# A change to a kernel

A Trainium2 kernel in raw Bass. Each change is traced through the code before it is run; then its result is given, and at the end why.

## The inputs

From the reference program:

~~~python
kernel_name = 'mk_decoder_preln_d1_seqx_r4_d9ed11'
~~~

The reference program's inputs, by name, type and shape:

~~~text
x: float32 [64, 128, 256]
ctx_1024: float32 [64, 128, 256]
L0_attn_qkv_w: float32 [256, 768]
L0_attn_qkv_b: float32 [768]
L0_attn_rq_w: float32 [256, 64]
L0_attn_rq_b: float32 [64]
L0_attn_rkv_w: float32 [256, 128]
L0_attn_rkv_b: float32 [128]
L0_attn_rout_w: float32 [64, 256]
L0_attn_rout_b: float32 [256]
L0_attn_out_w: float32 [256, 256]
L0_attn_out_b: float32 [256]
L0_attn_gl_w: float32 [16, 1]
L0_attn_gr_w: float32 [16, 1]
L0_xattn_Wq: float32 [256, 256]
L0_xattn_bq: float32 [256]
L0_xattn_Wk: float32 [256, 256]
L0_xattn_bk: float32 [256]
L0_xattn_Wv: float32 [256, 256]
L0_xattn_bv: float32 [256]
L0_xattn_gamma: float32 [256]
L0_xattn_beta: float32 [256]
L0_ffn_slot_init: float32 [64, 256]
L0_ffn_slot_scale: float32 [64, 1]
L0_ffn_w1: float32 [128, 512]
L0_ffn_b1: float32 [128]
L0_ffn_w2: float32 [64, 128]
L0_ffn_b2: float32 [64]
L0_ffn_gru_wih: float32 [768, 256]
L0_ffn_gru_whh: float32 [768, 256]
L0_ffn_gru_bih: float32 [768]
L0_ffn_gru_bhh: float32 [768]
L0_ffn_wv: float32 [256, 256]
L0_ffn_bv: float32 [256]
L0_ffn_wo: float32 [256, 256]
L0_ffn_bo: float32 [256]
L0_ffn_tau: float32 [1]
~~~

## The kernel

This version passes the check below. Parts that the changes do not touch are left out, as marked.

~~~python
from contextlib import ExitStack
import concourse.bass as bass
from concourse import mybir
F32 = mybir.dt.float32
BF16 = mybir.dt.bfloat16
ALU = mybir.AluOpType
ACT = mybir.ActivationFunctionType
AX = mybir.AxisListType
B, S, D = 64, 128, 256
C = D // 128
H, HD = 16, 16
LH, LAT = 4, S // 2
HW = 32
ONE = HD + 1
VW = H * (HD + 1)
NPAIR = B // 2
PT = 2 * S
# ... lines 18 to 38 left out
    def count(self, per, k):
        return self.i * (self.by * per) + (self.off * per + k)
    def turn(self, per, k):
        return self.i * (self.by // 2 * per) + (self.off // 2 * per + k)
def wait(eng, sem, value):
    if isinstance(value, int) and value <= 0:
        return
    eng.wait_ge(sem, value)
# ... lines 47 to 54 left out
def decoder(nc, a, out):
    with ExitStack() as ctx:
# ... lines 57 to 61 left out
        bank = [score_banks[:, b, :] for b in range(4)]
        side_banks = ctx.enter_context(nc.psum_tensor("side_banks", [128, 4, 512], F32))
# ... lines 64 to 112 left out
class CrossWeights:
    def __init__(self, nc, scope, sem):
# ... lines 115 to 119 left out
        self.w_v = sb("w_v_b", [128, C, D])
        self.b_v = sb("b_v_b", [128, D])
# ... lines 122 to 133 left out
def local_attention(nc, scope, sem, a, score_banks, side_banks, x_sb, ident, ident_bf, cross):
# ... lines 135 to 139 left out
    RV = LH * HD
# ... lines 141 to 144 left out
    w_v = sb("w_v", [128, C, VW + RV])
    b_v = sb("b_v", [128, VW + RV])
# ... lines 147 to 204 left out
    k_bank, q_bank, av_bank, back_bank = (side_banks[:, b, :] for b in range(4))
    v_bank, xT_bank, maxT_bank = (k_bank, q_bank), k_bank, av_bank
    lat_bank, latT_bank, lo_bank = av_bank, back_bank, (av_bank, back_bank)
    two_banks = side_banks[:, 0:2, :]
    mixT_bank, out_bank = back_bank, back_bank
# ... lines 210 to 220 left out
    q_filled, q_ready, k_filled, k_ready = s("q_filled"), s("q_ready"), s("k_filled"), s("k_ready")
    v_filled, v_ready = s("v_filled"), s("v_ready")
# ... lines 223 to 242 left out
    with nc.Block() as block:
        @block.sync
        def _(sp):
# ... lines 246 to 271 left out
            sp.dma_start(w_rout[HD:HD + 1, 0:D], a["attn_rout_b"].unsqueeze(0)).then_inc(out_loaded, 16)
# ... lines 273 to 280 left out
            sp.dma_start(cross.w_v[:], a["xattn_v_w"]).then_inc(cross_loaded, 16)
            for tile, src in ((cross.b_v, a["xattn_v_b"]), (cross.gamma, a["xattn_gamma"]), (cross.beta, a["xattn_beta"])):
# ... lines 283 to 289 left out
        def _(pe):
            def transpose_x(at):
                pe.wait_ge(xn_ready, at.count(1, 1))
                wait(pe, v_ready, at.count(2, -1))
                for tt in range(2):
                    for c in range(C):
                        mm = pe.transpose(xT_bank[:, c * PT + tt * S:c * PT + tt * S + S],
# ... lines 297 to 303 left out
            def project_k(at, e):
# ... lines 305 to 310 left out
                project(k_bank, e, 2).then_inc(k_filled, 1)
            def project_q(at, e):
                project(q_bank, e, 0).then_inc(q_filled, 1)
            def project_lat(at):
# ... lines 315 to 318 left out
                for c in range(C):
                    for tt in range(2):
                        half = slice(HALF * tt, HALF * tt + HALF)
                        pe.matmul(lat_bank[half, 256:384], w_lat[:, c, 0:HALF], xn_t[:, c, S * tt:S * tt + S],
# ... lines 323 to 328 left out
                for c in range(C):
                    mm = pe.matmul(lat_bank[:, 448:512], pooled[:, c, :], w_v[:, c, VW:],
                                   start=(c == 0), stop=(c == C - 1), skip_group_check=True)
                mm.then_inc(lat_filled, 1)
            def project_v(at, tt):
# ... lines 334 to 338 left out
                else:
                    pe.wait_ge(q_ready, at.count(1, 1))
                for c in range(C):
                    mm = pe.matmul(v_bank[tt][:, 0:VW], xn_t[:, c, S * tt:S * tt + S], w_v[:, c, 0:VW],
                                   start=(c == 0), stop=(c == C - 1), skip_group_check=True)
                mm.then_inc(v_filled, 1)
            def lat_scores(at):
# ... lines 346 to 348 left out
                pe.wait_ge(v_ready, at.count(2, 2))
# ... lines 350 to 362 left out
            def lat_values(at):
                pe.wait_ge(lT_ready, at.count(1, 1))
                pe.wait_ge(lat_ready, at.count(3, 3))
                pe.wait_ge(maxT_ready, at.count(2, 2))
                pe.sem_inc(pe_turn, 1)
                for tt in range(2):
                    half = slice(LAT * tt, LAT * tt + LAT)
                    for h in range(LH):
                        mm = pe.matmul(lo_bank[tt][HW * h:HW * h + HW, 0:128], rv_heads[at.par][half, h, :],
                                       lat_t[half, h, :], start=True, stop=True, skip_group_check=True)
                mm.then_inc(lo_filled, 1)
# ... lines 374 to 390 left out
            def scores(at, tt):
                if tt == 0:
                    pe.wait_ge(q_ready, at.count(1, 1))
# ... lines 394 to 404 left out
                for keys in range(2):
                    for e in range(2):
                        for i in range(4):
                            blocks = near_far(half(e), i)[:, :, 64:192].rearrange("p s (l k) -> p s l k", l=2)
                            pe.matmul(blocks[:, :, :, 32 * keys:32 * keys + 32], mask_to[group(i), keys, :],
                                      mask[group(i), keys, :, :].unsqueeze(1).to_broadcast([32, 2, 2, 32]),
                                      start=(keys == 0), stop=False, skip_group_check=True)
                for late in range(2):
                    for e in range(2):
                        for i in range(4):
                            mm = pe.matmul(near_far(half(e), i)[:, :, 128 * (1 - late):128 * (1 - late) + 64 * (1 + late)],
                                           q_f[at.par][group(i), e, S * tt + 64 * late:S * tt + 64 * late + 64],
                                           k_z[at.par][group(i), e, :, S * tt:S * tt + 64 * (1 + late)],
                                           start=False, stop=True, skip_group_check=True)
                mm.then_inc(sc_filled, 1)
            def max_transpose(at, tt):
# ... lines 421 to 427 left out
                pe.transpose(maxT_bank[:].bitcast(BF16)[:, 0:128], max_part[:, tt, :], ident_bf[:]).then_inc(maxT_filled, 1)
            def scores_t(at, tt):
# ... lines 430 to 433 left out
                toks = slice(S * tt, S * tt + S)
# ... lines 435 to 446 left out
            def values(at, tt):
                if tt == 0:
                    pe.wait_ge(v_ready, at.count(2, 2))
# ... lines 450 to 452 left out
                for h in range(H):
# ... lines 454 to 457 left out
                    mm = pe.matmul(av_bank[HW * j:HW * j + HW, 128 * g:128 * g + 128], v_heads[at.par][:, tt, h, :],
                                   probs_t[tt][:, 4 * g + slot_j, :], start=True, stop=True, skip_group_check=True)
                mm.then_inc(av_filled, 1)
            def back(at, tt):
# ... lines 462 to 466 left out
                for g in range(4):
                    mm = pe.transpose(back_bank[:, 128 * g:128 * g + 128], av_t[tt][:, g, :], ident[:])
# ... lines 469 to 484 left out
            def step(at):
                prev, old, following = at.back(), at.back(2), at.back(-1)
                if prev.real:
                    scores(prev, 0)
                if old.real:
                    back(old, 0)
                    remote_out(old)
                    values(old, 1)
                if prev.real:
                    scores(prev, 1)
                    max_transpose(prev, 0)
                if at.real:
                    project_k(at, 0)
                    project_k(at, 1)
                if old.real:
                    back(old, 1)
                if at.real:
                    project_q(at, 0)
                if prev.real:
                    scores_t(prev, 0)
                if at.real:
                    project_lat(at)
                    project_q(at, 1)
                if prev.real:
                    lat_transpose(prev)
                    max_transpose(prev, 1)
# ... lines 511 to 519 stand in the diff
                    transpose_x(following)
                if prev.real:
                    values(prev, 0)
                if old.real:
                    mix_transpose(old)
                if at.real:
                    lat_scores(at)
                if old.real:
                    project_out(old)
            pe.wait_ge(ident_made, 2)
            transpose_x(At(0, 0))
            pairs(pe, step, TAIL, ahead=1)
        @block.scalar
        def _(act):
            def copy_xn(at):
                act.wait_ge(xnT_filled, at.count(1, 1))
                wait(act, v_filled, at.count(2, 0))
                nc.scalar.activation(xn_t[:].rearrange("p c t -> p (c t)"), xT_bank[:],
                                     ACT.Copy).then_inc(xnT_ready, 1)
            def evac_k(at):
                act.wait_ge(k_filled, at.count(2, 2))
                wait(act, sct_filled, at.count(2, -2))
                if at.off == 0:
                    act.wait_ge(bias_made, 1)
                for half in range(2):
                    for e in range(2):
                        ins = nc.scalar.activation(k_z[at.par][:, e, half, :], k_bank[:, e * PT:e * PT + PT], ACT.Identity,
# ... lines 547 to 549 left out
            def evac_q(at):
                act.wait_ge(q_filled, at.count(2, 2))
                wait(act, sct_filled, at.count(2, -2))
                for e in range(2):
                    ins = nc.scalar.activation(q_f[at.par][:, e, :], q_bank[:, e * PT:e * PT + PT], ACT.Identity,
                                               bias=b_qk[:, e:e + 1])
                ins.then_inc(q_ready, 1)
# ... lines 557 to 561 left out
            def copy_lat_t(at):
                act.wait_ge(lT_filled, at.count(1, 1))
                wait(act, lo_filled, at.count(1, 0))
                nc.scalar.activation(lat_t[:].rearrange("p h t -> p (h t)"), latT_bank[:], ACT.Copy).then_inc(lT_ready, 1)
# ... lines 566 to 575 left out
            def copy_max(at, tt):
                act.wait_ge(maxT_filled, at.count(2, tt + 1))
                wait(act, sct_filled, at.count(2, tt - 1))
                nc.scalar.activation(max_t[:, tt, :], maxT_bank[:].bitcast(BF16)[:, 0:128],
# ... lines 580 to 586 left out
            def evac_av(at, tt):
                act.wait_ge(av_filled, at.count(2, tt + 1))
                wait(act, back_filled, at.count(2, tt - 1))
                nc.scalar.activation(av_t[tt][:].rearrange("p g t -> p (g t)"), av_bank[:],
# ... lines 591 to 596 left out
                act.wait_ge(mixT_filled, at.count(1, 1))
                wait(act, out_filled, at.count(1, 0))
                nc.scalar.activation(mix_t[:].rearrange("p t c n -> p (t c n)"), mixT_bank[:],
                                     ACT.Copy).then_inc(mixT_ready, 1)
            def by_group(w):
                return w[:].rearrange("p c g (hh d) -> p (c g) hh d", d=HD)
            def by_dim(w):
                return w[:].rearrange("p c g (d hh) -> p (c g) hh d", d=HD)
            def step(at):
                prev, old, following = at.back(), at.back(2), at.back(-1)
                if prev.real:
                    exp_lat(prev)
                if old.real:
                    copy_remote(old)
                    evac_av(old, 1)
                if prev.real:
                    copy_max(prev, 0)
                if at.real:
                    evac_k(at)
                if prev.real:
                    exp(prev, 0)
                if old.real:
# ... lines 619 to 628 stand in the diff
                if following.real:
                    copy_xn(following)
                if prev.real:
                    evac_av(prev, 0)
                if old.real:
                    copy_mix(old)
            copy_xn(At(0, 0))
            act.wait_ge(lat_loaded, 16)
            nc.scalar.activation(w_lat[:, :, HALF:], w_lat[:, :, HALF:], ACT.Copy, scale=0.5).then_inc(weights_made, 1)
            act.wait_ge(v_loaded, 16)
            nc.scalar.activation(w_v[:, :, VW:], raw_v[:, :, D:], ACT.Copy, scale=0.5).then_inc(weights_made, 1)
            nc.scalar.activation(w_v[:, :, 0:VW].rearrange("p c (h n) -> p c h n", n=HD + 1)[:, :, :, 0:HD],
                                 raw_v[:, :, 0:D].rearrange("p c (h n) -> p c h n", n=HD), ACT.Copy).then_inc(weights_made, 1)
            pairs(act, step, TAIL, ahead=1)
            act.wait_ge(cross_loaded, CROSS_LOADED)
            nc.scalar.activation(by_group(cross.w_qk), by_dim(raw_cross), ACT.Copy).then_inc(cross_made, 1)
            act.wait_ge(cross_made, 2)
        @block.vector
        def _(dve):
            def x_rows(at, tt):
                return x_sb[:, bass.ds(at.row + tt, 1), :].rearrange("p s d -> p (s d)")
            def x_pair(at):
# ... lines 651 to 672 left out
            def evac_lat(at):
# ... lines 674 to 676 left out
                nc.vector.scalar_tensor_tensor(rk_z[:], lat_bank[:, 384:448].unsqueeze(1).to_broadcast([128, LH, LAT]),
                                               b_lat[:, 1:2], head_rows[:].unsqueeze(2).to_broadcast([128, LH, LAT]),
                                               ALU.add, ALU.mult).then_inc(lat_ready, 1)
                wait(dve, lo_filled, at.count(1, -1))
                nc.vector.tensor_tensor(rv_heads[at.par][:, :, 0:HD], heads(lat_bank[:, 448:512], HD),
                                        heads(b_v[:, VW:], HD), ALU.add).then_inc(lat_ready, 1)
            def bias_v(at, tt):
                dve.wait_ge(v_filled, at.count(2, tt + 1))
                wait(dve, av_filled, at.count(2, -2))
                nc.vector.tensor_tensor(v_heads[at.par][:, tt, :, 0:HD + 1], heads(v_bank[tt][:, 0:VW], HD + 1),
                                        heads(b_v[:, 0:VW], HD + 1), ALU.add).then_inc(v_ready, 1)
            def lat_center(at):
                dve.wait_ge(ls_filled, at.count(1, 1))
                nc.vector.tensor_tensor(lat_masked[:].rearrange("p h t l -> p t h l"),
                                        two_banks[:, :, 0:LH * LAT].rearrange("p t (h l) -> p t h l", l=LAT),
                                        mask_lat[:].unsqueeze(1).to_broadcast([128, 2, LH, LAT]), ALU.add).then_inc(ls_step, 1)
# ... lines 693 to 697 left out
                nc.vector.tensor_tensor(lat_s[:].rearrange("p h t l -> p (h t) l"),
                                        lat_masked[:].rearrange("p h t l -> p (h t) l"),
                                        lat_max[:].rearrange("p h t -> p (h t)").unsqueeze(2)
                                        .to_broadcast([128, 2 * LH, LAT]), ALU.subtract).then_inc(ls_step, 1)
            def lat_norm(at):
# ... lines 703 to 709 left out
                nc.vector.scalar_tensor_tensor(lat_w[:].rearrange("p h t l -> p (h t) l"),
                                               lat_p[:].rearrange("p h t l -> p (h t) l"), lat_rows[:, 0:1],
                                               lat_inv[:].rearrange("p h t -> p (h t)").unsqueeze(2)
                                               .to_broadcast([128, 2 * LH, LAT]),
# ... lines 714 to 729 left out
            def normalise(at, tt):
                dve.wait_ge(back_filled, at.count(2, tt + 1))
                src = heads(back_bank[:], HW)
# ... lines 733 to 738 left out
                nc.vector.tensor_tensor(heads(attn[:, tt, :], HD), src[:, :, 0:HD],
                                        inv[:, tt, :].unsqueeze(2).to_broadcast([128, H, HD]),
# ... lines 741 to 755 left out
            def gate_columns():
                dve.wait_ge(v_loaded, 16)
                nc.vector.tensor_copy(heads(b_v[:, 0:VW], HD + 1)[:, :, 0:HD], heads(raw_bv[:, 0:D], HD)).then_inc(gates_step, 1)
                nc.vector.tensor_copy(b_v[:, VW:], raw_bv[:, D:]).then_inc(gates_step, 1)
                products = gate_terms[:].rearrange("p c (h n) -> p c h n", n=HD)
                by_l = gate_l[:].unsqueeze(1).unsqueeze(1)
                nc.vector.tensor_tensor(products[:, 0:2], raw_v[:, :, 0:D].rearrange("p c (h n) -> p c h n", n=HD),
                                        by_l.to_broadcast([128, 2, H, HD]), ALU.mult)
                nc.vector.tensor_tensor(products[:, 2:3], raw_bv[:, 0:D].rearrange("p (h n) -> p h n", n=HD).unsqueeze(1),
                                        by_l.to_broadcast([128, 1, H, HD]), ALU.mult).then_inc(made_terms, 1)
                dve.wait_ge(made_terms, 1)
                nc.vector.tensor_reduce(w_v[:, :, 0:VW].rearrange("p c (h n) -> p c h n", n=HD + 1)[:, :, :, HD],
                                        products[:, 0:2], AX.X, ALU.add).then_inc(gates_step, 1)
                nc.vector.tensor_reduce(heads(b_v[:, 0:VW], HD + 1)[:, :, HD], products[:, 2], AX.X,
                                        ALU.add).then_inc(gates_step, 1)
                dve.wait_ge(gates_step, 4)
            def remote_columns():
                dve.wait_ge(out_loaded, OUT_LOADED)
                nc.vector.tensor_tensor(heads(gate_terms[:, 3, :], HD), heads(w_rout[:, 0:D], HD),
                                        gate_r[:].unsqueeze(1).to_broadcast([128, H, HD]), ALU.mult).then_inc(gates_step, 1)
                dve.wait_ge(gates_step, 5)
                nc.vector.tensor_reduce(w_rout[:, D:], heads(gate_terms[:, 3, :], HD), AX.X, ALU.add).then_inc(gates_step, 1)
            def step(at):
                prev, old = at.back(), at.back(2)
                following, second = at.back(-1), at.back(-2)
# ... lines 781 to 794 left out
                if following.real:
                    x_scale(following)
                if old.real:
                    gate_value(old)
                if at.real:
                    bias_v(at, 0)
# ... lines 801 to 803 left out
                if at.real:
                    bias_v(at, 1)
                if second.real:
                    x_moments()
                if following.real:
                    pool_tokens(following)
# ... lines 810 to 838 left out
            nc.vector.tensor_tensor(b_k[:], b_qk[:, 2:4].unsqueeze(1).to_broadcast([128, 2, 2]),
                                    cross.row_half[:].unsqueeze(2).to_broadcast([128, 2, 2]), ALU.mult).then_inc(bias_made, 1)
# ... lines 841 to 846 left out
            nc.vector.tensor_copy(cross.slot_rows[:], cross.row_slot[:].unsqueeze(2).to_broadcast([128, 4, 128])).then_inc(zeroed, 1)
# ... lines 848 to 851 left out
            nc.vector.tensor_copy(mask_to[:, 1, 0:32], cross.diagonal[:, 0:1].to_broadcast([128, 32])).then_inc(zeroed, 1)
            nc.vector.tensor_copy(mask_to[:, 1, 32:64], cross.diagonal[:]).then_inc(zeroed, 1)
            nc.vector.tensor_copy(cross.mask_to[:, 1, 0:32], cross.diagonal[:, 31:32].to_broadcast([128, 32])).then_inc(zeroed, 1)
# ... lines 855 to 866 left out
            nc.vector.tensor_tensor(cross.b_k[:], cross.b_qk[:, 2:4].unsqueeze(1).to_broadcast([128, 2, 2]),
                                    cross.row_half[:].unsqueeze(2).to_broadcast([128, 2, 2]), ALU.mult).then_inc(cross_made, 1)
            dve.wait_ge(cross_made, 2)
        @block.gpsimd
        def _(pool):
# ... lines 872 to 885 left out
            def bias_x(at):
# ... lines 887 to 889 left out
                nc.gpsimd.tensor_tensor(x_bias[:], x_pair(at), b_out[:].unsqueeze(1).to_broadcast([128, 2, D]),
# ... lines 891 to 896 left out
            def mix(at):
                pool.wait_ge(mix_step, at.count(2, 1))
                pool.wait_ge(gate_ready, at.count(1, 1))
                nc.gpsimd.tensor_tensor(gated[:].rearrange("p t (h n) -> p (t h) n", n=HD),
                                        less[:].rearrange("p t (h n) -> p (t h) n", n=HD),
                                        gate[:].rearrange("p t h -> p (t h)").unsqueeze(2)
                                        .to_broadcast([128, 2 * H, HD]), ALU.mult).then_inc(mix_step, 1)
# ... lines 904 to 959 left out
def cross_attention(nc, scope, sem, a, score_banks, bank, x_sb, ident, ident_bf, cross, slot_weights):
# ... lines 961 to 969 left out
    out_stats = sb("out_stats", [128, 2, 6])
    out_moments = sb("out_moments", [128, 2, 2])
    out_var_eps = sb("out_var_eps", [128, 2])
    out_rstd = sb("out_rstd", [128, 2])
    xn = sb("xn", [128, 2, D])
    xn_t = sb("xn_t", [128, C, PT])
    ctx_t = sb("ctx_t", [128, C, PT])
    q_f = [sb(f"q_f{i}", [128, 2, PT]) for i in range(2)]
    k_z = [sb(f"k_z{i}", [128, 2, 2, PT]) for i in range(2)]
    v_raw = sb("v_raw", [128, 2, D])
    v_heads = [sb(f"v_heads{i}", [128, 2, H, HW]) for i in range(2)]
    q_tok = [sb(f"q_tok{i}", [128, 2, D]) for i in range(2)]
    neg_max = sb("neg_max", [128, 2, H])
    max_part = sb("max_part", [128, 2, 128], BF16)
    max_t = sb("max_t", [128, 2, 128], BF16)
    probs_t = [sb(f"probs_t{i}", [128, H, 128]) for i in range(2)]
    av_t = [sb(f"av_t{i}", [128, 4, 128]) for i in range(2)]
    sums = sb("sums", [128, 2, H])
    inv = sb("inv", [128, 2, H])
    attn = sb("attn", [128, 2, D])
    summed = sb("summed", [128, 2, D])
    normed = sb("normed", [128, 2, D])
# ... lines 992 to 998 stand in the diff
    ln_step, ln_eps, ln_scaled, xn_ready = s("ln_step"), s("ln_eps"), s("ln_scaled"), s("xn_ready")
    xnT_filled, xnT_ready, ctxT_filled, ctxT_ready = s("xnT_filled"), s("xnT_ready"), s("ctxT_filled"), s("ctxT_ready")
    q_filled, q_ready, k_filled, k_ready = s("q_filled"), s("q_ready"), s("k_filled"), s("k_ready")
    v_filled, v_ready, v_relu = s("v_filled"), s("v_ready"), s("v_relu")
    qT_filled, qT_ready = s("qT_filled"), s("qT_ready")
    sc_filled, max_done, max_step = s("sc_filled"), s("max_done"), s("max_step")
    maxT_filled, maxT_ready = s("maxT_filled"), s("maxT_ready")
    sct_filled, exp_done, masked = s("sct_filled"), s("exp_done"), s("masked")
    av_filled, av_ready, back_filled = s("av_filled"), s("av_ready"), s("back_filled")
    sum_step, attn_ready, sum_ready = s("sum_step"), s("attn_ready"), s("sum_ready")
    norm_step, norm_eps, norm_scaled, norm_ready = s("norm_step"), s("norm_eps"), s("norm_scaled"), s("norm_ready")
    shift_step, x_done = s("shift_step"), s("x_done")
    pool_turn, pe_turn = cross.pool_turn, cross.pe_turn
    source = a["ctx"].rearrange("s p d -> p s d")
    TAIL = 3
    def more(at):
        return not isinstance(at.i, int) or at.off + 1 < NPAIR
    with nc.Block() as block:
        @block.sync
        def _(sp):
            def load(at):
                wait(sp, ctxT_filled, at.count(1, -1))
                wait(sp, ctx_loaded[at.par], at.turn(16, 0))
                sp.dma_start(ctx_in[at.par][:], source[:, bass.ds(at.row, 2), :]).then_inc(ctx_loaded[at.par], 16)
            def step(at):
                if at.back(-2).real:
                    load(at.back(-2))
            load(At(0, 0))
            load(At(0, 1))
            slot_weights.load(sp)
            pairs(sp, step, TAIL, ahead=1)
            sp.wait_ge(slot_weights.loaded, slot_weights.all_loaded)
        @block.tensor
# ... lines 1032 to 1038 stand in the diff
                                          xn[:, tt, 128 * c:128 * c + 128], ident[:])
# ... lines 1040 to 1046 stand in the diff
                                          ctx_in[at.par][:, tt, 128 * c:128 * c + 128], ident[:])
                mm.then_inc(ctxT_filled, 1)
            def project(dst, e, first, src):
                for c in range(C):
                    mm = pe.matmul(dst[:, e * PT:e * PT + PT], cross.w_qk[:, c, first + e, :], src[:, c, :],
                                   start=(c == 0), stop=(c == C - 1), skip_group_check=True)
                return mm
            def project_k(at, e):
                if e == 0:
                    pe.wait_ge(ctxT_ready, at.count(1, 1))
                project(k_bank, e, 2, ctx_t).then_inc(k_filled, 1)
            def project_q(at, e):
                if e == 0:
                    pe.wait_ge(xnT_ready, at.count(1, 1))
                project(q_bank, e, 0, xn_t).then_inc(q_filled, 1)
# ... lines 1062 to 1069 stand in the diff
                pe.wait_ge(q_ready, at.count(1, 1))
                wait(pe, attn_ready, at.count(2, -2))
                for tt in range(2):
                    for e in range(2):
                        mm = pe.transpose(qT_bank[:, D * tt + 128 * e:D * tt + 128 * e + 128],
                                          q_f[at.par][:, e, S * tt:S * tt + S], ident[:])
                mm.then_inc(qT_filled, 1)
            def group(i):
                return slice(32 * i, 32 * i + 32)
            def half(i):
                return slice(64 * i, 64 * i + 64)
            def near_far(rows, i):
                return score_banks[rows, i, 0:384].rearrange("p (s k) -> p s k", s=2)
            def slot(i, j):
                return score_banks[:, i, 128 * j:128 * j + 128]
            def scores(at, tt):
                if tt == 0:
                    pe.wait_ge(q_ready, at.count(1, 1))
                    pe.wait_ge(k_ready, at.count(1, 1))
                else:
                    pe.wait_ge(max_done, at.count(2, 1))
                    pe.sem_inc(pe_turn, 1)
                if tt == 0:
                    wait(pe, exp_done, at.count(2, 0))
                    pe.sem_inc(pe_turn, 1)
                for keys in range(2):
                    for e in range(2):
                        for i in range(4):
                            blocks = near_far(half(e), i)[:, :, 64:192].rearrange("p s (l k) -> p s l k", l=2)
                            pe.matmul(blocks[:, :, :, 32 * keys:32 * keys + 32], cross.mask_to[group(i), keys, :],
                                      cross.mask[group(i), keys, :, :].unsqueeze(1).to_broadcast([32, 2, 2, 32]),
                                      start=(keys == 0), stop=False, skip_group_check=True)
                for late in range(2):
                    for e in range(2):
                        for i in range(4):
                            mm = pe.matmul(near_far(half(e), i)[:, :, 128 * (1 - late):128 * (1 - late) + 64 * (1 + late)],
                                           q_f[at.par][group(i), e, S * tt + 64 * late:S * tt + 64 * late + 64],
                                           k_z[at.par][group(i), e, :, S * tt:S * tt + 64 * (1 + late)],
                                           start=False, stop=True, skip_group_check=True)
                mm.then_inc(sc_filled, 1)
            def max_transpose(at, tt):
# ... lines 1111 to 1115 left out
                pe.transpose(maxT_bank[:].bitcast(BF16)[:, 0:128], max_part[:, tt, :], ident_bf[:]).then_inc(maxT_filled, 1)
            def scores_t(at, tt):
# ... lines 1118 to 1121 left out
                toks = slice(S * tt, S * tt + S)
# ... lines 1123 to 1134 left out
            def values(at, tt):
                if tt == 0:
                    pe.wait_ge(v_relu, at.count(1, 1))
# ... lines 1138 to 1140 left out
                for h in range(H):
# ... lines 1142 to 1145 left out
                    mm = pe.matmul(av_bank[HW * j:HW * j + HW, 128 * g:128 * g + 128], v_heads[at.par][:, tt, h, :],
                                   probs_t[tt][:, 4 * g + slot_j, :], start=True, stop=True, skip_group_check=True)
                mm.then_inc(av_filled, 1)
            def back(at, tt):
# ... lines 1150 to 1154 left out
                for g in range(4):
                    mm = pe.transpose(back_bank[:, 128 * g:128 * g + 128], av_t[tt][:, g, :], ident[:])
                mm.then_inc(back_filled, 1)
            def step(at):
                prev, old, following = at.back(), at.back(2), at.back(-1)
# ... lines 1160 to 1162 left out
                    back(old, 0)
                if at.real:
                    project_k(at, 0)
                if old.real:
                    values(old, 1)
                if prev.real:
                    scores(prev, 1)
                    max_transpose(prev, 0)
                if old.real:
                    back(old, 1)
                if at.real:
                    project_k(at, 1)
                    project_q(at, 0)
                if prev.real:
                    scores_t(prev, 0)
                if at.real:
                    project_q(at, 1)
                    project_v(at, 0)
                if prev.real:
                    max_transpose(prev, 1)
                    scores_t(prev, 1)
                if at.real:
# ... lines 1185 to 1192 stand in the diff
            transpose_ctx(At(0, 0))
            transpose_x(At(0, 0))
            pairs(pe, step, TAIL, ahead=1)
        @block.scalar
        def _(act):
            def copy_xn(at):
                act.wait_ge(xnT_filled, at.count(1, 1))
                wait(act, q_filled, at.count(2, 0))
                nc.scalar.activation(xn_t[:].rearrange("p c t -> p (c t)"), xT_bank[:],
                                     ACT.Copy).then_inc(xnT_ready, 1)
            def copy_ctx(at):
                act.wait_ge(ctxT_filled, at.count(1, 1))
                wait(act, v_filled, at.count(2, 0))
                nc.scalar.activation(ctx_t[:].rearrange("p c t -> p (c t)"), ctxT_bank[:],
                                     ACT.Copy).then_inc(ctxT_ready, 1)
            def evac_k(at):
                act.wait_ge(k_filled, at.count(2, 2))
                wait(act, sct_filled, at.count(2, -2))
                for half in range(2):
                    for e in range(2):
                        ins = nc.scalar.activation(k_z[at.par][:, e, half, :], k_bank[:, e * PT:e * PT + PT], ACT.Relu,
                                                   bias=cross.b_k[:, half, e:e + 1],
                                                   scale=cross.row_half[:, half:half + 1])
                ins.then_inc(k_ready, 1)
            def evac_q(at):
                act.wait_ge(q_filled, at.count(2, 2))
                wait(act, sct_filled, at.count(2, -2))
                for e in range(2):
                    ins = nc.scalar.activation(q_f[at.par][:, e, :], q_bank[:, e * PT:e * PT + PT], ACT.Relu,
# ... lines 1222 to 1228 stand in the diff
            def copy_q_tok(at):
                act.wait_ge(qT_filled, at.count(1, 1))
                wait(act, sum_ready, at.count(1, -1))
                for tt in range(2):
                    ins = nc.scalar.activation(
                        q_tok[at.par][:, tt, :].rearrange("p (r e n) -> p e r n", e=2, n=HD),
                        qT_bank[:, D * tt:D * tt + D].rearrange("p (e r n) -> p e r n", e=2, n=HD), ACT.Copy)
                ins.then_inc(qT_ready, 1)
            def copy_max(at, tt):
                act.wait_ge(maxT_filled, at.count(2, tt + 1))
                wait(act, sct_filled, at.count(2, tt - 1))
                nc.scalar.activation(max_t[:, tt, :], maxT_bank[:].bitcast(BF16)[:, 0:128],
                                     ACT.Copy).then_inc(maxT_ready, 1)
            def exp(at, tt):
                act.wait_ge(sct_filled, at.count(2, tt + 1))
                wait(act, av_filled, at.count(2, tt - 1))
                nc.scalar.activation(probs_t[tt][:].rearrange("p h q -> p (h q)"),
                                     score_banks[:].rearrange("p b n -> p (b n)"), ACT.Exp,
                                     scale=SCALE).then_inc(exp_done, 1)
            def evac_av(at, tt):
                act.wait_ge(av_filled, at.count(2, tt + 1))
                wait(act, back_filled, at.count(2, tt - 1))
                nc.scalar.activation(av_t[tt][:].rearrange("p g t -> p (g t)"), av_bank[:],
                                     ACT.Copy).then_inc(av_ready, 1)
            def step(at):
                prev, old, following = at.back(), at.back(2), at.back(-1)
                if old.real:
                    evac_av(old, 1)
                if prev.real:
                    copy_max(prev, 0)
                if at.real:
                    evac_k(at)
                if prev.real:
                    exp(prev, 0)
                    copy_max(prev, 1)
                if at.real:
                    evac_q(at)
                if prev.real:
                    exp(prev, 1)
                if at.real:
# ... lines 1269 to 1276 stand in the diff
            copy_xn(At(0, 0))
            pairs(act, step, TAIL, ahead=1)
        @block.vector
        def _(dve):
            def x_rows(at, tt):
                return x_sb[:, bass.ds(at.row + tt, 1), :].rearrange("p s d -> p (s d)")
            def norm_stats(src, stats, step):
                for tt in range(2):
                    ins = nc.vector.bn_stats(stats[:, tt, :], src(tt))
                ins.then_inc(step, 1)
            def norm_moments(moments, stats, step):
                for tt in range(2):
                    ins = nc.vector.bn_aggr(moments[:, tt, :], stats[:, tt, :])
                ins.then_inc(step, 1)
            def norm_scale(src, dst, moments, rstd, done):
                for tt in range(2):
                    ins = nc.vector.tensor_scalar(dst[:, tt, :], src(tt), moments[:, tt, 0:1], rstd[:, tt:tt + 1],
                                                  ALU.subtract, ALU.mult)
                ins.then_inc(done, 1)
            def x_stats(at):
                norm_stats(lambda tt: x_rows(at, tt), stats, ln_step)
            def x_moments():
                norm_moments(moments, stats, ln_step)
            def x_scale(at):
                dve.wait_ge(ln_scaled, at.count(1, 1))
                wait(dve, xnT_filled, at.count(1, 0))
                norm_scale(lambda tt: x_rows(at, tt), xn, moments, rstd, xn_ready)
            def row_max(at, tt):
                dve.wait_ge(sc_filled, at.count(2, tt + 1))
                for late in range(2):
                    ins = nc.vector.tensor_reduce(neg_max[:, tt, :].rearrange("p (i s l) -> p i s l", i=4, s=2)[:, :, :, late],
                                                  all_scores[:, :, :, 128 * (1 - late):128 * (1 - late) + 64 * (1 + late)],
                                                  AX.X, ALU.max, negate=True)
                ins.then_inc(max_done, 1)
            def max_parts(at, tt):
                dve.wait_ge(max_done, at.count(2, tt + 1))
                wait(dve, maxT_filled, at.count(2, tt - 1))
                parts = max_part[:, tt, :].rearrange("p (i u j) -> p u i j", i=4, j=4)
                src = neg_max[:, tt, :].rearrange("p (i j) -> p i j", j=4)
# ... lines 1316 to 1326 stand in the diff
                nc.vector.tensor_scalar(sums[:, tt, :], src[:, :, ONE], 1e-30, None, ALU.max).then_inc(sum_step, 1)
                dve.wait_ge(sum_step, at.count(4, 2 * tt + 1))
                nc.vector.reciprocal(inv[:, tt, :], sums[:, tt, :]).then_inc(sum_step, 1)
                dve.wait_ge(sum_step, at.count(4, 2 * tt + 2))
                wait(dve, sum_ready, at.count(1, 0))
                nc.vector.tensor_tensor(attn[:, tt, :].rearrange("p (h n) -> p h n", n=HD), src[:, :, 0:HD],
                                        inv[:, tt, :].unsqueeze(2).to_broadcast([128, H, HD]),
                                        ALU.mult).then_inc(attn_ready, 1)
            def sum_stats(at):
                dve.wait_ge(sum_ready, at.count(1, 1))
                norm_stats(lambda tt: summed[:, tt, :], out_stats, norm_step)
            def sum_moments():
                norm_moments(out_moments, out_stats, norm_step)
            def out_scale(at):
                dve.wait_ge(norm_scaled, at.count(1, 1))
                wait(dve, x_done, at.count(1, 0))
                norm_scale(lambda tt: summed[:, tt, :], normed, out_moments, out_rstd, norm_ready)
            def step(at):
                prev, old, older = at.back(), at.back(2), at.back(3)
                following, second = at.back(-1), at.back(-2)
                if prev.real:
                    row_max(prev, 0)
                    max_parts(prev, 0)
                if old.real:
                    normalise(old, 0)
                if older.real:
                    out_scale(older)
                if prev.real:
                    row_max(prev, 1)
                    max_parts(prev, 1)
                if old.real:
                    normalise(old, 1)
                if following.real:
                    x_scale(following)
                if old.real:
                    sum_stats(old)
                if second.real:
                    x_stats(second)
                    dve.wait_ge(ln_step, second.count(2, 1))
# ... lines 1366 to 1372 stand in the diff
                    x_moments()
            for i in range(2):
                nc.vector.memset(v_heads[i][:], 0.0).then_inc(set_up, 1)
            nc.vector.memset(max_part[:], 0.0).then_inc(set_up, 1)
            dve.wait_ge(set_up, 3)
            for i in range(2):
                ins = nc.vector.memset(v_heads[i][:, :, :, ONE:ONE + 1], 1.0)
            ins.then_inc(set_up, 1)
            for k in range(2):
                x_stats(At(0, k))
                dve.wait_ge(ln_step, 2 * k + 1)
                x_moments()
                if k == 0:
                    x_scale(At(0, 0))
            pairs(dve, step, TAIL, ahead=1)
        @block.gpsimd
        def _(pool):
            def x_pair(at):
                return x_sb[:, bass.ds(at.row, 2), :]
            def one_over_deviation(at, moments, var_eps, rstd, step, with_eps, done):
                pool.wait_ge(step, at.count(2, 2))
                nc.gpsimd.tensor_tensor(var_eps[:], moments[:, :, 1], cross.eps[:], ALU.add).then_inc(with_eps, 1)
                pool.wait_ge(with_eps, at.count(1, 1))
# ... lines 1396 to 1412 left out
            def scale_normed(at):
                pool.wait_ge(norm_ready, at.count(1, 1))
                nc.gpsimd.tensor_tensor(scaled[:], normed[:], cross.gamma[:].unsqueeze(1).to_broadcast([128, 2, D]),
                                        ALU.mult).then_inc(shift_step, 1)
                pool.wait_ge(shift_step, at.count(2, 1))
                nc.gpsimd.tensor_tensor(shifted[:], scaled[:], cross.beta[:].unsqueeze(1).to_broadcast([128, 2, D]),
# ... lines 1419 to 1438 left out
def slots(nc, scope, sem, a, out, bank, x_sb, ident, w):
# ... lines 1440 to 1498 left out
    with nc.Block() as block:
        @block.vector
        def _(dve):
# ... lines 1502 to 1508 left out
            nc.vector.tensor_copy(bv_cols[:], w.bv[:].unsqueeze(2).to_broadcast([128, C, 128])).then_inc(prep_v, 1)
# ... lines 1510 to 1577 left out
    with nc.Block() as block:
# ... lines 1579 to 1589 left out
        def _(pe):
# ... lines 1591 to 1598 left out
            def route(at):
                pe.wait_ge(hid_ready, at.count(1, 1))
                wait(pe, logit_ready, at.count(1, 0))
                for tt in range(2):
                    mm = pe.matmul(logit_bank[:, SLOTS * tt:SLOTS * tt + SLOTS], h_t[:, S * tt:S * tt + S], w.w2[:],
                                   start=True, stop=True, skip_group_check=True)
                mm.then_inc(logit_filled, 1)
            def transpose_x(at):
                pe.wait_ge(xn_ready, at.count(1, 1))
                wait(pe, xnT_ready, at.count(1, 0))
                for tt in range(2):
                    for c in range(C):
                        mm = pe.transpose(tr_bank[:, c * PT + tt * S:c * PT + tt * S + S],
# ... lines 1612 to 1709 left out
        def _(dve):
# ... lines 1711 to 1739 left out
            def route_logits(at):
                dve.wait_ge(logit_filled, at.count(1, 1))
                wait(dve, exp_ready, at.count(1, 0))
                nc.vector.scalar_tensor_tensor(logits[:], logit_bank[:, 0:2 * SLOTS].rearrange("p (t n) -> p t n", t=2),
                                               inv_tau[:, 0:1], w.b2[:].unsqueeze(1).to_broadcast([128, 2, SLOTS]),
# ... lines 1745 to 1793 left out
            def step(at):
                following, second = at.back(-1), at.back(-2)
                norms = at.real and following.real
                routed, fed, updated, given = (at.back(k) for k in (1, 2, 3, 4))
                if norms:
                    dve.wait_ge(ln_step, following.count(2, 1))
# ... lines 1800 to 1810 left out
                if at.real and second.real:
                    dve.wait_ge(ln_step, following.count(2, 2))
# ... lines 1813 to 1818 left out
                if norms:
                    norm_scale(following)
# ... lines 1821 to 1836 left out
        def _(pool):
# ... lines 1838 to 1852 left out
            def bias_x(at):
                wait(pool, y_ready, at.count(1, 0))
                nc.gpsimd.tensor_tensor(x_bias[:], x_sb[:, bass.ds(at.row, 2), :],
                                        w.b_o[:].unsqueeze(1).to_broadcast([128, 2, D]), ALU.add).then_inc(xb_ready, 1)
# ... lines 1857 to 1867 left out
def kernel(**inputs):
# ... lines 1869 to 1920 left out
    out = nc.dram_tensor("out", (B, S, D), mb.dt.float32, kind="ExternalOutput").ap()
    decoder(nc, args, out)
    return run_bass_kernel_spmd(nc, [arrays], core_ids=[0]).results[0]["out"]
~~~

## The check

Each version is built for the chip and then run in the instruction-level simulator with its race detector on. The run must end, and the outputs must be finite and agree with the reference within bounds. A version can fail by a data race, a semaphore race, a deadlock, NaN or inf, wrong values, a read of memory that it has not written, or a refusal by the build. The simulator fills memory that was never written with NaN and refuses most reads of bytes that still belong to an earlier tile. The race detector takes semaphore waits and drains, with what follows from them, as order. Queue order serves between TensorE's matmuls and transposes, except in the row-tile case below; on another engine it does not order a compute instruction's write after an earlier compute instruction's read, whatever the distance. It also counts as data races, when nothing orders them, two engines on one PSUM bank and 32-partition quadrant, reads included; two matmuls from different row tiles of one tiling mode into one bank and quadrant; and two Pool instructions in which different Q7 cores both read or both write the same 16 partitions, the cores being counted from each operand's start partition. A wait on an engine's compute instruction covers its earlier compute instructions. Most reads of SBUF or PSUM bytes last written under another tensor's name are refused, padding included.

## Change 1, to the kernel above

~~~diff
--- before.py
+++ after.py
@@ -511,9 +511,8 @@
                 if at.real:
                     project_v(at, 0)
                 if prev.real:
+                    lat_values(prev)
                     scores_t(prev, 1)
-                if prev.real:
-                    lat_values(prev)
                 if at.real:
                     project_v(at, 1)
                 if following.real:
@@ -619,10 +618,9 @@
                     gate_tanh(old)
                 if prev.real:
                     copy_max(prev, 1)
+                    copy_lat_t(prev)
                 if at.real:
                     evac_q(at)
-                if prev.real:
-                    copy_lat_t(prev)
                 if prev.real:
                     copy_lat_out(prev)
                     exp(prev, 1)
@@ -992,7 +990,7 @@
     scaled = sb("scaled", [128, 2, D])
     shifted = sb("shifted", [128, 2, D])
     k_bank, q_bank, av_bank, back_bank = bank[4:8]
-    v_bank, ctxT_bank, xT_bank, maxT_bank, qT_bank = k_bank, k_bank, q_bank, av_bank, back_bank
+    v_bank, ctxT_bank, xT_bank, maxT_bank, qT_bank = (k_bank, q_bank), k_bank, q_bank, av_bank, back_bank
     all_scores = score_banks[:, :, 0:384].rearrange("p b (s k) -> p b s k", s=2)
     set_up = s("set_up")
     ctx_loaded = [s(f"ctx_loaded{i}") for i in range(2)]
@@ -1032,7 +1030,7 @@
         def _(pe):
             def transpose_x(at):
                 pe.wait_ge(xn_ready, at.count(1, 1))
-                wait(pe, q_ready, at.count(1, 0))
+                wait(pe, v_ready, at.count(2, 0))
                 for tt in range(2):
                     for c in range(C):
                         mm = pe.transpose(xT_bank[:, c * PT + tt * S:c * PT + tt * S + S],
@@ -1040,7 +1038,7 @@
                 mm.then_inc(xnT_filled, 1)
             def transpose_ctx(at):
                 pe.wait_ge(ctx_loaded[at.par], at.turn(16, 16))
-                wait(pe, v_ready, at.count(1, 0))
+                wait(pe, v_ready, at.count(2, -1))
                 for tt in range(2):
                     for c in range(C):
                         mm = pe.transpose(ctxT_bank[:, c * PT + tt * S:c * PT + tt * S + S],
@@ -1062,8 +1060,10 @@
             def project_v(at, tt):
                 if tt == 0:
                     pe.wait_ge(k_ready, at.count(1, 1))
+                else:
+                    pe.wait_ge(q_ready, at.count(1, 1))
                 for c in range(C):
-                    mm = pe.matmul(v_bank[:, D * tt:D * tt + D], ctx_t[:, c, S * tt:S * tt + S], cross.w_v[:, c, :],
+                    mm = pe.matmul(v_bank[tt][:, 0:D], ctx_t[:, c, S * tt:S * tt + S], cross.w_v[:, c, :],
                                    start=(c == 0), stop=(c == C - 1), skip_group_check=True)
                 mm.then_inc(v_filled, 1)
             def transpose_q(at):
@@ -1185,8 +1185,8 @@
                     project_v(at, 1)
                     transpose_q(at)
                 if following.real:
+                    transpose_ctx(following)
                     transpose_x(following)
-                    transpose_ctx(following)
                 if prev.real:
                     values(prev, 0)
             pe.wait_ge(set_up, 4)
@@ -1222,7 +1222,7 @@
                                                bias=cross.b_qk[:, e:e + 1])
                 ins.then_inc(q_ready, 1)
             def relu_v(at):
-                act.wait_ge(v_ready, at.count(1, 1))
+                act.wait_ge(v_ready, at.count(2, 2))
                 wait(act, av_filled, at.count(2, -2))
                 nc.scalar.activation(v_heads[at.par][:, :, :, 0:HD], v_raw[:].rearrange("p t (h n) -> p t h n", n=HD),
                                      ACT.Relu).then_inc(v_relu, 1)
@@ -1269,8 +1269,8 @@
                     copy_q_tok(at)
                     relu_v(at)
                 if following.real:
+                    copy_ctx(following)
                     copy_xn(following)
-                    copy_ctx(following)
                 if prev.real:
                     evac_av(prev, 0)
             copy_ctx(At(0, 0))
@@ -1316,11 +1316,11 @@
                 nc.vector.tensor_copy(parts[:, 0], src).then_inc(max_step, 1)
                 dve.wait_ge(max_step, at.count(4, 2 * tt + 1))
                 nc.vector.tensor_tensor(parts[:, 1], src, parts[:, 0], ALU.subtract).then_inc(max_step, 1)
-            def bias_v(at):
-                dve.wait_ge(v_filled, at.count(2, 2))
-                wait(dve, v_relu, at.count(1, 0))
-                nc.vector.tensor_tensor(v_raw[:], v_bank[:].rearrange("p (t d) -> p t d", t=2),
-                                        cross.b_v[:].unsqueeze(1).to_broadcast([128, 2, D]), ALU.add).then_inc(v_ready, 1)
+            def bias_v(at, tt):
+                dve.wait_ge(v_filled, at.count(2, tt + 1))
+                if tt == 0:
+                    wait(dve, v_relu, at.count(1, 0))
+                nc.vector.tensor_tensor(v_raw[:, tt, :], v_bank[tt][:, 0:D], cross.b_v[:], ALU.add).then_inc(v_ready, 1)
             def normalise(at, tt):
                 dve.wait_ge(back_filled, at.count(2, tt + 1))
                 src = back_bank[:].rearrange("p (h n) -> p h n", n=HW)
@@ -1366,7 +1366,8 @@
                 if old.real:
                     dve.wait_ge(norm_step, old.count(2, 1))
                 if at.real:
-                    bias_v(at)
+                    bias_v(at, 0)
+                    bias_v(at, 1)
                 if old.real:
                     sum_moments()
                 if second.real:
~~~

### Trace

1. Hunks in order.
 - Local PE step: `lat_values(prev)` moves ahead of `scores_t(prev, 1)`. Buffers: `lo_bank` (av and back banks), `lat_t`, `rv_heads`.
 - Local ACT step: `copy_lat_t(prev)` moves ahead of `evac_q(at)`. It reads back_bank and writes `lat_t`.
 - Cross `v_bank` becomes `(k_bank, q_bank)`, which are bank 4 and bank 5.
 - Cross `transpose_x` waits `v_ready` at 2f instead of `q_ready` at f.
 - Cross `transpose_ctx` waits `v_ready` at 2f-1 instead of f.
 - Cross `project_v` gains a `q_ready` wait for tt=1 and writes `v_bank[tt][:, 0:D]`.
 - PE and ACT steps: ctx now comes before x in both the transposes and the copies.
 - `relu_v` waits `v_ready` at count(2, 2).
 - `bias_v` splits in two, with `v_ready` rising by 2 per pair, and its DVE caller makes both calls.

2. Local `lat_values` moved. It waits `lT_ready` (1,1), `lat_ready` (3,3) and `maxT_ready` (2,2), all for prev. Does it rely on a wait inside `scores_t(prev, 1)`? It writes av_bank columns 0:128 and back_bank columns 0:128. The last visible reader of av_bank is `copy_max(prev, 1)`, closed by `maxT_ready` at 2p+2. The last reader of back_bank is `copy_lat_t(prev)`, closed by `lT_ready`. The DVE read of `lat_bank` by `evac_lat(at)` also uses av_bank. `max_transpose(prev, 1)` already writes all four quadrants of that bank earlier in PE order, so the order must exist before it; its waits are left out. That write stands ahead of both moved calls, so the swap does not alter its order.

3. Row tiles in that neighbourhood. `lat_values` uses rows 0-63 into av_bank and rows 64-127 into back_bank, so its two row tiles never share a bank. `scores_t` now follows it; its body is left out, but the exp that consumes it reads `score_banks`, not the side banks. Before it now stands `project_v(at, 0)`, full K, into k_bank. `pe.sem_inc(pe_turn, 1)` travels inside the function. No shared bank arises.

4. Is there a cycle? PE stops in `lat_values(p)` for `copy_lat_t(p)`. ACT reaches that after `copy_max(p, 1)`, which needs `maxT_filled` 2p+2 (issued earlier on PE) and `sct_filled` 2p (the previous pair's). `copy_lat_t` then needs `lT_filled` p+1, from `lat_transpose(prev)`, also earlier on PE, and `lo_filled` p. In this step `scores_t(prev, 1)` is needed only by `exp(prev, 1)`, which comes later on ACT.
 The delayed `evac_q(at)` needs `q_filled` 2a+2, from before `lat_transpose`, and `sct_filled` 2a-2. Could `lat_transpose(prev)` itself need `q_ready(a)`? The nearest PE user of `q_ready(a)` is `project_v(at, 1)`, which comes later. On DVE, `bias_v(at, 0)` needs `project_v(at, 0)`, which PE issues after `lat_transpose`. Whatever feeds that transpose therefore already stood before `bias_v(at, 0)`. With the first trip (prev not real) both moved calls are skipped; in the tail (at not real) `lat_values` still has its producers, `copy_lat_t(prev)` and `copy_max(prev, 1)` in the same step and `evac_lat` in the step before. No wait turns on itself.

5. Who relied on `lo_filled` covering `scores_t(prev, 1)`? `evac_k` and `evac_q` wait `sct_filled` at count(2, -2), and `copy_max` waits `sct_filled`, all by name. `copy_lat_t` and `evac_lat` use `lo_filled` for `lat_t` and `rv_heads`, which `lat_values` reads. The local `exp` body is left out; the printed uses keep their cover.

6. Cross `project_v`. For tt=0: `k_ready` a+1 means `evac_k` has read bank 4. For tt=1: `q_ready` a+1 means `evac_q` has read bank 5. The shape is [128, 256] at columns 0:256 of a 512-column bank, with `start` on c=0, and no other open group lives there. Deadlock? `evac_q(at)` follows `copy_max(prev, 1)` on ACT, whose `max_transpose(prev, 1)` is issued before `project_v(at, 1)`; `project_q(at, 1)` is earlier too. It completes.

7. `bias_v`. For pair 0: `v_filled` 1, then 2; for pair 5: 11, then 12. It reads bank 4 after `project_v(at, 0)`, while PE may write bank 5, a different bank. The operands are [128, 256] from `v_bank[tt]`, `cross.b_v` and `v_raw[:, tt, :]`: one PSUM input, legal on VectorE. Is the tt=1 write to `v_raw` protected against `relu_v` of the previous pair? The tt=0 call waited `v_relu` at a, earlier on the same queue, and that relu read both halves.
 `relu_v` waits 2a+2, so both halves are written. Pair 0 gives 2, pair 31 gives 64. Only DVE increments `v_ready`, so no other increment can meet these waits.

8. `transpose_ctx(f)` into bank 4. The wait at 2f-1 gives, for f=1, value 1: `bias_v(0, 0)` is complete. For f=31 it gives 61, which is `bias_v(30, 0)`. For f=0 the value is -1 and is skipped, and nothing has been read. Is 2f-1 one too small? Value 2f belongs to the bank 5 read, which this bank does not need, so the count fits.

9. `transpose_x(f)` into bank 5. At 2f, `bias_v(f-1, 1)` is done: f=1 gives 2, f=31 gives 62. The dropped `q_ready` f wait: `project_v(f-1, 1)` took `q_ready` f on PE earlier, so `evac_q` has left the bank. Closed by `pe.wait_ge(q_ready, at.count(1, 1))` in the new `else`.

10. Copies swapped. `copy_ctx(f)` waits `v_filled` 2f, so both projections have read `ctx_t`; `copy_xn(f)` waits `q_filled` 2f. PE issues ctx first and x second, the same order as ACT, also in the prologue. `project_k(f, 0)` overwrites bank 4 only after `ctxT_ready`, and `project_q(f, 0)` overwrites bank 5 only after `xnT_ready`. DVE's `x_scale` needs `xnT_filled` at f+1 only in the following step, so the later `transpose_x` starves nothing there.
 Does DVE reach `bias_v(at)` without `transpose_x(f)`? Before it come `x_scale(following)`, needing `xnT_filled` of the pairs before f, and `sum_stats(old)`, which concerns an older pair. The old code already held PE on `v_ready` at `transpose_ctx` before `values(prev, 0)`, so the position of that dependency is unchanged.

11. Weighing. Every old consumer of cross `v_ready` in printed lines was rescaled. Left-out lines could hold another, though none of the remaining buffers calls for one. The riskiest new access is `project_v(at, 1)` into q_bank followed by `transpose_x(following)`, closed by the `q_ready` wait and by `wait(pe, v_ready, at.count(2, 0))`. The forecast is that the version passes.

Verdict before the run: it passes the check (chance of passing: 88 in 100).

### Result

The version passed the check. It also gave the right result on a Trainium2 chip.

## Why change 1 passed

A near version failed with a data race:

~~~text
PsumBankConflict: PSUM bank conflict (core 0): DVE READ(side_banks) and the earlier PE WRITE(side_banks) both use PSUM bank 4, partitions 0-31, and nothing orders them: the earlier instruction is PE instruction #7060 and engine DVE is only synchronized with PE instructions through #7058.
Prior Instruction I-4125 :  PE Matmult out=[dt.float32@side_banks_set+256:[[2048, 128], [1, 256]]] in=[dt.float32@w_v_b_set+256:[[512, 128], [1, 256]], dt.float32@c_ctx_t_set+384:[[512, 128], [1, 128]]] start_tensor_calc=False stop_tensor_calc=True tile_size=(128, 128) tile_position=(0, 0)  update:S[c_v_filled]++1
[cut]
~~~

From that version to this one (the hunks that bear on the fault; 2 others are left out):

~~~diff
--- before.py
+++ after.py
@@ -991,5 +991,5 @@
     shifted = sb("shifted", [128, 2, D])
     k_bank, q_bank, av_bank, back_bank = bank[4:8]
-    v_bank, ctxT_bank, xT_bank, maxT_bank, qT_bank = k_bank, k_bank, q_bank, av_bank, back_bank
+    v_bank, ctxT_bank, xT_bank, maxT_bank, qT_bank = (k_bank, q_bank), k_bank, q_bank, av_bank, back_bank
     all_scores = score_banks[:, :, 0:384].rearrange("p b (s k) -> p b s k", s=2)
     set_up = s("set_up")
@@ -1031,5 +1031,5 @@
             def transpose_x(at):
                 pe.wait_ge(xn_ready, at.count(1, 1))
-                wait(pe, q_ready, at.count(1, 0))
+                wait(pe, v_ready, at.count(2, 0))
                 for tt in range(2):
                     for c in range(C):
@@ -1039,5 +1039,5 @@
             def transpose_ctx(at):
                 pe.wait_ge(ctx_loaded[at.par], at.turn(16, 16))
-                wait(pe, v_ready, at.count(2, 0))
+                wait(pe, v_ready, at.count(2, -1))
                 for tt in range(2):
                     for c in range(C):
@@ -1061,6 +1061,8 @@
                 if tt == 0:
                     pe.wait_ge(k_ready, at.count(1, 1))
+                else:
+                    pe.wait_ge(q_ready, at.count(1, 1))
                 for c in range(C):
-                    mm = pe.matmul(v_bank[:, D * tt:D * tt + D], ctx_t[:, c, S * tt:S * tt + S], cross.w_v[:, c, :],
+                    mm = pe.matmul(v_bank[tt][:, 0:D], ctx_t[:, c, S * tt:S * tt + S], cross.w_v[:, c, :],
                                    start=(c == 0), stop=(c == C - 1), skip_group_check=True)
                 mm.then_inc(v_filled, 1)
@@ -1319,5 +1321,5 @@
                 if tt == 0:
                     wait(dve, v_relu, at.count(1, 0))
-                nc.vector.tensor_tensor(v_raw[:, tt, :], v_bank[:, D * tt:D * tt + D], cross.b_v[:], ALU.add).then_inc(v_ready, 1)
+                nc.vector.tensor_tensor(v_raw[:, tt, :], v_bank[tt][:, 0:D], cross.b_v[:], ALU.add).then_inc(v_ready, 1)
             def normalise(at, tt):
                 dve.wait_ge(back_filled, at.count(2, tt + 1))
~~~

The place where it could most easily have broken is the split of cross `bias_v`: VectorE reads the first half of V while TensorE may still be writing the second. `dve.wait_ge(v_filled, at.count(2, tt + 1))` lets the tt=0 read start after `project_v(at, 0)` only.

In the near version both halves sat in one bank, `v_bank[:, D * tt:D * tt + D]`. The message shows it: a PE matmul writes `side_banks` at column offset 256, 256 wide, with `c_ctx_t` at 384 (c=1, tt=1), updating `c_v_filled`. VectorE reads the same bank 4 and is synchronized only through PE #7058, not #7060. The DVE instruction is cut from the message, but in this block VectorE reads bank 4 only in `bias_v`, and only its tt=0 call does not wait for the tt=1 matmul.

The rule, in the PSUM skill page and the check alike, is that two engines must be kept apart by bank and quadrant, not by address; disjoint columns do not help.

Here `(k_bank, q_bank)` puts tt=1 in the other bank. That bank's earlier reader, `evac_q`, is closed by the new `pe.wait_ge(q_ready, at.count(1, 1))`. Reuse is closed by `wait(pe, v_ready, at.count(2, -1))` for the first bank and `wait(pe, v_ready, at.count(2, 0))` for the second.

The trace in hindsight. Steps 6 to 9 decided it; step 7 names the near version's hazard when it says PE "may write bank 5, a different bank". Recounted, its values hold: `v_filled` 1 and 2 for pair 0, 11 and 12 for pair 5; `v_ready` 64 after pair 31; 2f-1 is 61 and 2f is 62 at f=31.

Steps 2 and 4 rested on left-out waits of `max_transpose` and `lat_transpose`, steps 3 and 5 on the left-out body of local `exp`, and step 11 on unprinted uses of `v_ready`. The pass settles those doubts for the check, and the chip run gave the right result.

To carry over. When one wait for a whole PSUM result is split into waits per half, check that the half being read and the half still being written lie in different banks, then recheck the waits that guard each bank's earlier reader and its next writer.
